# PSUM budget rework: placement of the sign scratch output and of the scaled-quarter buffers in the GNN residual layernorm kernel

A Trainium2 kernel in raw Bass, reviewed for correctness before it was run.

## The reference

~~~python
import numpy as np
import jax
import jax.numpy as jnp
def _softmax(x, axis=-1):
    return jax.nn.softmax(x, axis=axis)
def _gelu(x):
    return jax.nn.gelu(x, approximate=True)
def _silu(x):
    return jax.nn.silu(x)
def _sigmoid(x):
    return jax.nn.sigmoid(x)
def _layernorm(x, axis=-1, eps=1e-05):
    m = jnp.mean(x, axis=axis, keepdims=True)
    v = jnp.var(x, axis=axis, keepdims=True)
    return (x - m) / jnp.sqrt(v + eps)
def _scatter_add(tgt, idx, src, axis=0):
    return tgt.at[idx].add(src)
def _segment_sum(src, seg, n):
    return jax.ops.segment_sum(src, seg, n)
kernel_name = 'mk_adj_resnorm_d1_adj_r2_c579a3'
def setup_inputs(seed: int=0):
    np.random.seed(seed)
    _w = jnp.asarray
    def _rec_inputs():
        import jax
        import jax.numpy as jnp
        _gk = jax.random.key(seed)
        x = -0.0002928 + 1 * jax.random.normal(jax.random.fold_in(_gk, 1), (4096, 256), jnp.float32)
        _a = jax.random.bernoulli(jax.random.fold_in(_gk, 2), 0.00195312, (4096, 4096))
        _a = jnp.logical_or(_a, jnp.swapaxes(_a, -1, -2))
        _a = jnp.logical_or(_a, jnp.eye(4096, dtype=bool))
        _af = _a.astype(jnp.float32)
        _af = _af * jax.random.uniform(jax.random.fold_in(_gk, 3), (4096, 4096), jnp.float32, 0.05, 5.41998)
        adj = _af
        return (x, adj)
    x, adj = _rec_inputs()
    def _L0_gnn_setup():
        import jax, jax.numpy as jnp
        import numpy as np
        N = 4096
        D = 256
        EPS = 1e-12
        key = jax.random.key(seed)
        k1, k2 = jax.random.split(key)
        cur = jax.random.normal(k1, (N, D), dtype=jnp.float32)
        incidence_m = jax.random.normal(k2, (N, N), dtype=jnp.float32)
        return {'cur': cur, 'incidence_m': incidence_m}
    _L0_gnn_all = _L0_gnn_setup()
    _L0_gnn_in = {k: v for k, v in _L0_gnn_all.items() if k in ()}
    del _L0_gnn_all
    return {'x': x, 'adj': adj}
def reference(x, adj):
    import jax
    import jax.numpy as jnp
    def _L0_gnn_ref(cur, incidence_m):
        import jax, jax.numpy as jnp
        import numpy as np
        N = 4096
        D = 256
        EPS = 1e-12
        mask = incidence_m > 0
        head = jax.lax.stop_gradient(mask.astype(incidence_m.dtype))
        head = head / jnp.maximum(jnp.sqrt(jnp.sum(head * head, axis=-1, keepdims=True)), EPS)
        inc = incidence_m + head
        edge_fea = inc @ cur
        edge_degree = jnp.sum(inc, axis=-1, keepdims=True)
        return edge_fea / edge_degree
    x = _layernorm(x + _L0_gnn_ref(x, adj), axis=-1)
    return x
_drawn_inputs = setup_inputs
def setup_inputs(seed=0):
    import zlib
    import numpy as np
    out = dict(_drawn_inputs(seed))
    spreads = {}
    factors = {}
    for name, (base, spread) in spreads.items():
        noise = np.random.default_rng([zlib.crc32(name.encode()), seed]).standard_normal(out[name].shape)
        drawn = base * np.exp(spread * noise) if base else spread * noise
        out[name] = jnp.asarray(drawn.astype(out[name].dtype))
    for name, factor in factors.items():
        out[name] = (out[name] * factor).astype(out[name].dtype)
    return out
~~~

## The kernel before

This version passed the check below.

~~~python
import concourse.bass as bass
from concourse import mybir
from contextlib import ExitStack
def gnn_resnorm_kernel(nc: bass.Bass, x: bass.AP, adj: bass.AP, out: bass.AP):
    fp32 = mybir.dt.float32
    fp32r = mybir.dt.float32r
    bf16 = mybir.dt.bfloat16
    ALU = mybir.AluOpType
    ACT = mybir.ActivationFunctionType
    P = 128
    N, D = x.shape
    TILES = N // P
    SQ = 32
    G = P // SQ
    COLS = N // G
    B = COLS // SQ
    NATIVE = 6
    SPLIT = B - NATIVE
    EPS = 1e-5
    SIGN_SCALE = 2.0 ** 60
    SIGN_BIAS = -2.0 ** -90
    FOUR_DMAS = 16 * G
    PORT_ORDER = [0, 2, 1, 3]
    adj_v = adj.rearrange("(t q r) (g c) -> t g r q c", q=G, r=SQ, g=G)
    x_v = x.rearrange("(g b j) d -> g j b d", g=G, j=SQ)
    x_rows = x.rearrange("(t p) d -> t p d", p=P)
    out_rows = out.rearrange("(t p) d -> t p d", p=P)
    ctx = ExitStack()
    with ctx:
        def sb(name, shape, dt):
            return ctx.enter_context(nc.sbuf_tensor(name, shape, dt))
        def pb(name, shape, dt):
            return ctx.enter_context(nc.psum_tensor(name, shape, dt))
        def sem(name):
            return ctx.enter_context(nc.semaphore(name))
        raw = sb("raw", [P, 2, G, COLS], fp32)
        inc = sb("inc", [P, G, COLS], fp32)
        incT = sb("incT", [P, 2, B, G, SQ], fp32)
        x_split = sb("x_split", [P, SPLIT, 2, D], fp32r)
        x_native = sb("x_native", [P, NATIVE, D], fp32)
        inc_split0 = sb("inc_split0", [P, 2, SPLIT, G, SQ], fp32r)
        with nc.sbuf_tensor("x_stage", [P, SPLIT, D], fp32) as x_stage:
            pass
        inc_split1 = sb("inc_split1", [P, 2, SPLIT, G, SQ], fp32r)
        inc_split = [inc_split0, inc_split1]
        rows = sb("rows", [P, 7, D], fp32)
        xres = rows[:, 0:2, :]
        y_main = rows[:, 2, :]
        y = rows[:, 3:5, :]
        result = rows[:, 5:7, :]
        sign_out = sb("sign_out", [P, COLS], mybir.dt.int32)
        part_sums = sb("part_sums", [P, 2, 2, G], fp32)
        count = sb("count", [P, 2, G], fp32)
        norm = sb("norm", [P, 2, G], fp32)
        half = sb("half", [P, G], fp32)
        minus_half = sb("minus_half", [P, 1], fp32)
        sign_bias = sb("sign_bias", [P, 1], fp32)
        table_load = sb("table_load", [P, 1], fp32)
        quad_sum = sb("quad_sum", [P, P], fp32)
        own_quarter = sb("own_quarter", [P, G], fp32)
        deg_pick = sb("deg_pick", [P, G], fp32)
        deg = sb("deg", [P, 1], fp32)
        rdeg = sb("rdeg", [P, 1], fp32)
        stats = sb("stats", [P, 6], fp32)
        stats_seen = sb("stats_seen", [P, 1], fp32)
        mean_var = sb("mean_var", [P, 2, 2], fp32)
        var_eps = sb("var_eps", [P, 2], fp32)
        rstd = sb("rstd", [P, 2], fp32)
        scaled = [pb(f"scaled{i}", [P, COLS], fp32) for i in range(2)]
        edge = [pb(f"edge{i}", [P, 512], fp32) for i in range(2)]
        sums = [pb(f"sums{i}", [P, 512], fp32) for i in range(2)]
        first_sums = [sums[0], sums[1], edge[0], edge[1]]
        raw_in = [[sem(f"raw_in{s}{k}") for k in range(G)] for s in range(2)]
        x_in = [sem(f"x_in{i}") for i in range(4)]
        x_native_in = sem("x_native_in")
        x_hi_by_act = sem("x_hi_by_act")
        x_lo_by_pool = sem("x_lo_by_pool")
        x_lo_by_dve = sem("x_lo_by_dve")
        xres_in = [sem(f"xres_in{s}") for s in range(2)]
        consts_ready = sem("consts_ready")
        const_step = sem("const_step")
        signs_ready = sem("signs_ready")
        first_summed = sem("first_summed")
        first_count = sem("first_count")
        first_norm = sem("first_norm")
        summed = sem("summed")
        count_ready = sem("count_ready")
        norm_ready = sem("norm_ready")
        scaled_ready = sem("scaled_ready")
        inc_ready = sem("inc_ready")
        incT_ready = sem("incT_ready")
        hi_by_act = sem("hi_by_act")
        hi_by_pool = sem("hi_by_pool")
        lo_by_pool = sem("lo_by_pool")
        native_done = sem("native_done")
        edge_ready = sem("edge_ready")
        dve_step = sem("dve_step")
        y_ready = sem("y_ready")
        var_ready = sem("var_ready")
        rstd_ready = sem("rstd_ready")
        result_ready = sem("result_ready")
        stored = [sem(f"stored{s}") for s in range(2)]
        block = ctx.enter_context(nc.Block())
        PAIRS = TILES // 2
        FIRST_SPLIT = 2
        X_AT = [0, 7, 14, 20, SPLIT]
        X_LO_POOL = [0, 1]
        X_LO_DVE = [2, 3]
        ACT_HI = [0, 3]
        POOL_HI = [1, 2]
        def x_part(c, h):
            return x_split[:, X_AT[c]:X_AT[c + 1], h, :]
        def x_staged(c):
            return x_stage[:, X_AT[c]:X_AT[c + 1], :]
        def hi_of(s, q):
            return inc_split[s][:, 0, :, q, :]
        def lo_of(s, q):
            return inc_split[s][:, 1, :, q, :]
        def steps_to(t):
            return 5 * t - FIRST_SPLIT if t >= FIRST_SPLIT else 4 * t
        def load_piece(eng, t, s, k, g):
            eng.dma_start(raw[SQ * g:SQ * (g + 1), s, k, :], adj_v[t, g, :, k, :]).then_inc(raw_in[s][k], 16)
        @block.sync
        def _(sp):
            def load_quarter(t, s, k, reuse):
                if reuse:
                    sp.wait_ge(inc_ready, G * t - 2 * G + k + 1)
                for g in PORT_ORDER:
                    load_piece(sp, t, s, k, g)
            def load_residual(t, s, reuse):
                if reuse:
                    sp.wait_ge(y_ready, t - 1)
                sp.dma_start(xres[:, s, :], x_rows[t]).then_inc(xres_in[s], 16)
            def store(t, s):
                sp.wait_ge(result_ready, t + 1)
                sp.dma_start(out_rows[t], result[:, s, :]).then_inc(stored[s], 16)
            for k in range(G):
                for g in (0, 1):
                    load_piece(sp, 0, 0, k, g)
            for g in PORT_ORDER:
                sp.dma_start(x_native[SQ * g:SQ * (g + 1), :, :], x_v[g, :, SPLIT:B, :]).then_inc(x_native_in, 16)
            for k in range(G):
                load_quarter(1, 1, k, False)
            for c in range(4):
                for g in PORT_ORDER:
                    sp.dma_start(x_stage[SQ * g:SQ * (g + 1), X_AT[c]:X_AT[c + 1], :],
                                 x_v[g, :, X_AT[c]:X_AT[c + 1], :]).then_inc(x_in[c], 16)
            for s in range(2):
                load_residual(s, s, False)
            for s in range(2):
                for k in range(G):
                    load_quarter(2 + s, s, k, True)
            with sp.Fori(2, PAIRS) as u:
                for s in range(2):
                    t = 2 * u + s
                    for k in range(G):
                        load_quarter(t, s, k, True)
                    store(t - 4, s)
                    load_residual(t - 2, s, True)
            for s in range(2):
                store(TILES - 4 + s, s)
                load_residual(TILES - 2 + s, s, True)
            for s in range(2):
                store(TILES - 2 + s, s)
            for s in range(2):
                sp.wait_ge(stored[s], 16 * PAIRS)
        @block.scalar
        def _(act):
            def sign_quarter(t, s, u, q, first=False, reuse=True):
                act.wait_ge(raw_in[s][q], (u + 1) * FOUR_DMAS)
                if not first:
                    act.wait_ge(signs_ready, G * t + q)
                if q == 0 and reuse:
                    act.wait_ge(summed, t - 2)
                nc.scalar.activation(sign_out[:, :], raw[:, s, q, :], ACT.Sign, scale=SIGN_SCALE,
                                     bias=sign_bias[:, 0:1], accum_out=part_sums[:, s, 1, q:q + 1]).then_inc(signs_ready, 1)
            def scale_quarter(t, s, q, first=False):
                if first:
                    act.wait_ge(first_norm, q + 1)
                elif q == 0:
                    act.wait_ge(norm_ready, t)
                if not first or q >= 2:
                    act.wait_ge(inc_ready, G * t + q - 1)
                nc.scalar.mul(scaled[q % 2][:, :], raw[:, s, q, :], norm[:, s, q:q + 1]).then_inc(scaled_ready, 1)
            def round_quarter(t, s, q, reuse=True, staged=False):
                if reuse:
                    act.wait_ge(edge_ready, t - 1)
                if staged:
                    act.wait_ge(x_lo_by_pool, len(X_LO_POOL))
                    act.wait_ge(x_lo_by_dve, len(X_LO_DVE))
                act.wait_ge(incT_ready, G * t + q + 1)
                nc.scalar.copy(hi_of(s, q), incT[:, s, 0:SPLIT, q, :]).then_inc(hi_by_act, 1)
            def split_x_hi(c):
                act.wait_ge(x_in[c], FOUR_DMAS)
                nc.scalar.copy(x_part(c, 0), x_staged(c)).then_inc(x_hi_by_act, 1)
            def tile(t, s, u, signs1=True, signs2=True, reuse=True, staged=False):
                scale_quarter(t, s, 2)
                if signs1:
                    sign_quarter(t + 1, 1 - s, u + s, 2)
                    sign_quarter(t + 1, 1 - s, u + s, 3)
                round_quarter(t, s, 0, reuse, staged)
                scale_quarter(t, s, 3)
                if signs2:
                    sign_quarter(t + 2, s, u + 1, 0)
                if signs1:
                    scale_quarter(t + 1, 1 - s, 0)
                if signs2:
                    sign_quarter(t + 2, s, u + 1, 1)
                if signs1:
                    scale_quarter(t + 1, 1 - s, 1)
                round_quarter(t, s, 3, reuse, staged)
            for k in range(G):
                for g in (2, 3):
                    load_piece(act, 0, 0, k, g)
            act.wait_ge(consts_ready, 1)
            nc.scalar.activation(table_load[:, :], sign_bias[:, :], ACT.Sign)
            sign_quarter(0, 0, 0, 0, first=True, reuse=False)
            sign_quarter(0, 0, 0, 1, reuse=False)
            scale_quarter(0, 0, 0, first=True)
            sign_quarter(0, 0, 0, 2, reuse=False)
            scale_quarter(0, 0, 1, first=True)
            sign_quarter(0, 0, 0, 3, reuse=False)
            scale_quarter(0, 0, 2, first=True)
            scale_quarter(0, 0, 3, first=True)
            for q in range(G):
                sign_quarter(1, 1, 0, q, reuse=False)
            for q in range(G):
                scale_quarter(1, 1, q)
            for c in range(4):
                split_x_hi(c)
            for q in range(G):
                sign_quarter(2, 0, 1, q, reuse=False)
            scale_quarter(2, 0, 0)
            scale_quarter(2, 0, 1)
            sign_quarter(3, 1, 1, 0)
            sign_quarter(3, 1, 1, 1)
            tile(2, 0, 1, reuse=False)
            tile(3, 1, 1, staged=True)
            with act.Fori(2, PAIRS - 1) as u:
                tile(2 * u, 0, u)
                tile(2 * u + 1, 1, u)
            tile(TILES - 2, 0, PAIRS - 1, signs2=False)
            tile(TILES - 1, 1, PAIRS - 1, signs1=False, signs2=False)
        @block.gpsimd
        def _(pool):
            nc.gpsimd.memset(quad_sum[:, :], 0.0).then_inc(const_step, 1)
            nc.gpsimd.memset(half[:, :], 0.5)
            nc.gpsimd.memset(minus_half[:, :], -0.5)
            nc.gpsimd.memset(sign_bias[:, :], SIGN_BIAS)
            nc.gpsimd.memset(own_quarter[:, :], 0.0).then_inc(const_step, 1)
            pool.wait_ge(const_step, 2)
            for g in range(G):
                v = quad_sum[:, :].rearrange("p (g j) -> p g j", g=G)
                nc.gpsimd.affine_select(out=v, in_=v, compare_op=ALU.not_equal, fill=0.5, base=-SQ * g,
                                        pattern=[[0, G], [-1, SQ]], channel_multiplier=1).then_inc(const_step, 1)
                pool.wait_ge(const_step, 3 + g)
            for g in range(G):
                last = nc.gpsimd.memset(own_quarter[SQ * g:SQ * (g + 1), g:g + 1], 2.0)
            last.then_inc(consts_ready, 1)
            def norm_of(t, s):
                pool.wait_ge(count_ready, t)
                nc.gpsimd.tensor_tensor(norm[:, s, :], count[:, s, :], half[:, :], ALU.pow).then_inc(norm_ready, 1)
            def rstd_of(t, s):
                pool.wait_ge(var_ready, t + 1)
                nc.gpsimd.tensor_tensor(rstd[:, s:s + 1], var_eps[:, s:s + 1], minus_half[:, :],
                                        ALU.pow).then_inc(rstd_ready, 1)
            def low_quarter(t, s, q, reuse=False, behind=None):
                if reuse:
                    pool.wait_ge(edge_ready, t - 1)
                if behind is not None:
                    pool.wait_ge(incT_ready, G * t + behind + 1)
                t_split = t - FIRST_SPLIT
                if q in ACT_HI:
                    pool.wait_ge(hi_by_act, len(ACT_HI) * t_split + ACT_HI.index(q) + 1)
                else:
                    pool.wait_ge(hi_by_pool, len(POOL_HI) * t_split + POOL_HI.index(q) + 1)
                nc.gpsimd.tensor_tensor(lo_of(s, q), incT[:, s, 0:SPLIT, q, :], hi_of(s, q).bitcast(fp32),
                                        ALU.subtract).then_inc(lo_by_pool, 1)
            def round_quarter(t, s, q):
                nc.gpsimd.tensor_scalar(hi_of(s, q), incT[:, s, 0:SPLIT, q, :], 1.0, 1.0,
                                        ALU.mult, ALU.mult).then_inc(hi_by_pool, 1)
            def split_x_lo(c):
                pool.wait_ge(x_hi_by_act, c + 1)
                nc.gpsimd.tensor_tensor(x_part(c, 1), x_staged(c), x_part(c, 0).bitcast(fp32),
                                        ALU.subtract).then_inc(x_lo_by_pool, 1)
            def tile(t, s, reuse=True, staged=False, more=True):
                if more:
                    norm_of(t + 1, 1 - s)
                if staged:
                    pool.wait_ge(x_hi_by_act, len(X_AT) - 1)
                    pool.wait_ge(x_lo_by_dve, len(X_LO_DVE))
                low_quarter(t, s, 0, reuse, behind=1)
                round_quarter(t, s, 1)
                rstd_of(t - 2, s)
                low_quarter(t, s, 1, behind=2)
                round_quarter(t, s, 2)
                low_quarter(t, s, 2)
                low_quarter(t, s, 3)
            for q in range(G):
                pool.wait_ge(first_count, q + 1)
                nc.gpsimd.tensor_tensor(norm[:, 0, q:q + 1], count[:, 0, q:q + 1], half[:, 0:1],
                                        ALU.pow).then_inc(first_norm, 1)
            norm_of(1, 1)
            for c in X_LO_POOL:
                split_x_lo(c)
            norm_of(2, 0)
            tile(2, 0, reuse=False)
            tile(3, 1, staged=True)
            with pool.Fori(2, PAIRS - 1) as u:
                tile(2 * u, 0)
                tile(2 * u + 1, 1)
            tile(TILES - 2, 0)
            tile(TILES - 1, 1, more=False)
            for s in range(2):
                rstd_of(TILES - 2 + s, s)
        @block.vector
        def _(dve):
            def split_x_lo(c):
                dve.wait_ge(x_hi_by_act, c + 1)
                nc.vector.tensor_tensor(x_part(c, 1), x_staged(c), x_part(c, 0).bitcast(fp32),
                                        ALU.subtract).then_inc(x_lo_by_dve, 1)
            def first_count_of(q):
                dve.wait_ge(first_summed, q + 1)
                nc.vector.tensor_scalar(count[:, 0, q:q + 1], first_sums[q][:, 0:1], float(N // 2), 1.0,
                                        ALU.add, ALU.max).then_inc(first_count, 1)
            def count_of(t, s):
                dve.wait_ge(summed, t)
                nc.vector.tensor_scalar(count[:, s, :], sums[s][:, G:2 * G], float(N // 2), 1.0,
                                        ALU.add, ALU.max).then_inc(count_ready, 1)
            def inc_quarter(t, s, q, reuse=True, reuse_deg=True):
                if reuse:
                    dve.wait_ge(incT_ready, G * t - G + q + 1)
                if reuse_deg and q == 0:
                    dve.wait_ge(summed, t)
                dve.wait_ge(scaled_ready, G * t + q + 1)
                nc.vector.scalar_tensor_tensor(inc[:, q, :], raw[:, s, q, :], 0.0, scaled[q % 2][:, :],
                                               ALU.is_gt, ALU.add,
                                               accum_out=part_sums[:, s, 0, q:q + 1]).then_inc(inc_ready, 1)
            def transpose_quarter(t, s, q, slot_split=True, reuse_slot=True):
                if q == 0:
                    if slot_split:
                        dve.wait_ge(lo_by_pool, G * (t - FIRST_SPLIT) - G)
                    elif reuse_slot:
                        dve.wait_ge(edge_ready, t - 1)
                    if slot_split:
                        dve.wait_ge(native_done, t - 1 - FIRST_SPLIT)
                dve.wait_ge(inc_ready, G * t + q + 1)
                nc.vector.transpose(incT[:, s, :, q, :],
                                    inc[:, q, :].rearrange("p (b j) -> p b j", j=SQ)).then_inc(incT_ready, 1)
            def residual(t, s, u, native=False):
                def step(ins):
                    ins.then_inc(dve_step, 1)
                def after(k):
                    dve.wait_ge(dve_step, steps_to(t) + k - (1 if native and k > 2 else 0))
                dve.wait_ge(summed, t + 2)
                step(nc.vector.scalar_tensor_tensor(deg_pick[:, :], sums[s][:, 0:G], 1.0, own_quarter[:, :],
                                                    ALU.mult, ALU.mult, accum_out=deg[:, :]))
                yield
                after(1)
                step(nc.vector.reciprocal(rdeg[:, :], deg[:, :]))
                yield
                dve.wait_ge(edge_ready, t + 1)
                dve.wait_ge(xres_in[s], 16 * (u + 1))
                after(2)
                if native:
                    nc.vector.scalar_tensor_tensor(y[:, s, :], edge[s][:, 0:D], rdeg[:, :], xres[:, s, :],
                                                   ALU.mult, ALU.add).then_inc(y_ready, 1)
                else:
                    step(nc.vector.scalar_tensor_tensor(y_main[:, :], edge[s][:, D:2 * D], rdeg[:, :], xres[:, s, :],
                                                        ALU.mult, ALU.add))
                    yield
                    after(3)
                    nc.vector.scalar_tensor_tensor(y[:, s, :], edge[s][:, 0:D], rdeg[:, :], y_main[:, :],
                                                   ALU.mult, ALU.add).then_inc(y_ready, 1)
                yield
                dve.wait_ge(y_ready, t + 1)
                step(nc.vector.bn_stats(stats[:, :], y[:, s, :]))
                yield
                after(4)
                nc.vector.tensor_copy(stats_seen[:, :], stats[:, 0:1])
                step(nc.vector.bn_aggr(mean_var[:, s, :], stats[:, :]))
                yield
                after(5)
                nc.vector.tensor_scalar(var_eps[:, s:s + 1], mean_var[:, s, 1:2], EPS, None,
                                        ALU.add).then_inc(var_ready, 1)
                yield
            def normalise(t, s, u, reuse):
                dve.wait_ge(rstd_ready, t + 1)
                if reuse:
                    dve.wait_ge(stored[s], 16 * u)
                nc.vector.tensor_scalar(result[:, s, :], y[:, s, :], mean_var[:, s, 0:1], rstd[:, s:s + 1],
                                        ALU.subtract, ALU.mult).then_inc(result_ready, 1)
            def tile(t, s, u, native=False, slot_split=True, norm_before=True, reuse_result=True, more=True):
                steps = residual(t - 2, s, u - 1, native)
                inc_quarter(t, s, 0)
                next(steps, None)
                if norm_before:
                    normalise(t - 3, 1 - s, u - 2 + s, reuse_result)
                inc_quarter(t, s, 1)
                next(steps, None)
                transpose_quarter(t, s, 0, slot_split)
                next(steps, None)
                inc_quarter(t, s, 2)
                next(steps, None)
                if more:
                    count_of(t + 1, 1 - s)
                transpose_quarter(t, s, 1, slot_split)
                next(steps, None)
                inc_quarter(t, s, 3)
                next(steps, None)
                transpose_quarter(t, s, 2, slot_split)
                next(steps, None)
                transpose_quarter(t, s, 3, slot_split)
            first_count_of(0)
            first_count_of(1)
            inc_quarter(0, 0, 0, False, False)
            first_count_of(2)
            transpose_quarter(0, 0, 0, False, False)
            inc_quarter(0, 0, 1, False, False)
            first_count_of(3)
            transpose_quarter(0, 0, 1, False, False)
            inc_quarter(0, 0, 2, False, False)
            transpose_quarter(0, 0, 2, False, False)
            inc_quarter(0, 0, 3, False, False)
            transpose_quarter(0, 0, 3, False, False)
            count_of(1, 1)
            for q in range(G):
                inc_quarter(1, 1, q, True, False)
                transpose_quarter(1, 1, q, False, False)
            for c in X_LO_DVE:
                split_x_lo(c)
            count_of(2, 0)
            tile(2, 0, 1, native=True, slot_split=False, norm_before=False)
            tile(3, 1, 1, native=True, slot_split=False, reuse_result=False)
            tile(4, 0, 2, reuse_result=False)
            tile(5, 1, 2)
            with dve.Fori(3, PAIRS - 1) as u:
                tile(2 * u, 0, u)
                tile(2 * u + 1, 1, u)
            tile(TILES - 2, 0, PAIRS - 1)
            tile(TILES - 1, 1, PAIRS - 1, more=False)
            normalise(TILES - 3, 1, PAIRS - 2, True)
            for s in range(2):
                for _ in residual(TILES - 2 + s, s, PAIRS - 1):
                    pass
                normalise(TILES - 2 + s, s, PAIRS - 1, True)
        @block.tensor
        def _(pe):
            def sum_first(q):
                pe.wait_ge(signs_ready, q + 1)
                nc.tensor.matmul(first_sums[q][:, 0:1], quad_sum[:, :], part_sums[:, 0, 1, q:q + 1],
                                 start=True, stop=True).then_inc(first_summed, 1)
            def sum_signs(t, s):
                pe.wait_ge(signs_ready, G * t + G)
                nc.tensor.matmul(sums[s][:, G:2 * G], quad_sum[:, :], part_sums[:, s, 1, :],
                                 start=True, stop=True).then_inc(summed, 1)
            def sum_quadrants(t, s, reuse=True, signs=True, first=False):
                pe.wait_ge(incT_ready, G * t + G)
                if signs:
                    pe.wait_ge(signs_ready, G * t + 3 * G)
                if first:
                    pe.wait_ge(first_count, G)
                else:
                    pe.wait_ge(count_ready, t)
                if reuse:
                    pe.wait_ge(dve_step, steps_to(t - 2) + 1)
                nc.tensor.matmul(sums[s][:, 0:2 * G], quad_sum[:, :],
                                 part_sums[:, s, :, :].rearrange("p k q -> p (k q)"),
                                 start=True, stop=True).then_inc(summed, 1)
            def native_matmul(s, b, x_of_b, start, stop):
                return nc.tensor.matmul(edge[s][:, 0:D], incT[:, s, b, :, :].rearrange("p q j -> p (q j)"), x_of_b,
                                        start=start, stop=stop)
            def native_tile(t, s, middle):
                pe.wait_ge(incT_ready, G * t + G)
                if t == 0:
                    pe.wait_ge(x_native_in, FOUR_DMAS)
                for n in range(NATIVE):
                    if n in middle:
                        middle[n]()
                    native_matmul(s, SPLIT + n, x_native[:, n, :], n == 0, False)
                for b in range(SPLIT):
                    if t == 0 and b in X_AT:
                        pe.wait_ge(x_in[X_AT.index(b)], FOUR_DMAS)
                    if NATIVE + b in middle:
                        middle[NATIVE + b]()
                    last = native_matmul(s, b, x_stage[:, b, :], False, b == SPLIT - 1)
                return last
            def native_products(t, s, signs):
                pe.wait_ge(incT_ready, G * t + G)
                pe.wait_ge(y_ready, t - 1)
                for n in range(NATIVE):
                    last = native_matmul(s, SPLIT + n, x_native[:, n, :], n == 0, False)
                    if n == SUMS_AT:
                        sum_quadrants(t, s, signs=signs)
                last.then_inc(native_done, 1)
            def split_products(t, s, first):
                pe.wait_ge(lo_by_pool, G * (t - FIRST_SPLIT) + G)
                if first:
                    pe.wait_ge(x_lo_by_pool, len(X_LO_POOL))
                    pe.wait_ge(x_lo_by_dve, len(X_LO_DVE))
                for b in range(SPLIT):
                    for c0, c1 in ((0, D), (D, 2 * D)) if b == 0 else ((0, 2 * D),):
                        nc.tensor.matmul(edge[s][:, c0:c1], inc_split[s][:, 0, b, :, :].rearrange("p q j -> p (q j)"),
                                         x_split[:, b, :, :].rearrange("p h d -> p (h d)")[:, c0:c1],
                                         start=False, stop=False)
                    last = nc.tensor.matmul(edge[s][:, D:2 * D], inc_split[s][:, 1, b, :, :].rearrange("p q j -> p (q j)"),
                                            x_split[:, b, 0, :], start=False, stop=(b == SPLIT - 1))
                last.then_inc(edge_ready, 1)
            SUMS_AT = 3
            def tile(t, s, signs=True, first=False):
                native_products(t, s, signs)
                split_products(t, s, first)
            pe.wait_ge(consts_ready, 1)
            for q in range(G):
                sum_first(q)
            native_tile(0, 0, {3: lambda: sum_signs(1, 1)}).then_inc(edge_ready, 1)
            native_tile(1, 1, {12: lambda: sum_quadrants(0, 0, reuse=False, first=True),
                               26: lambda: sum_quadrants(1, 1, reuse=False)}).then_inc(edge_ready, 1)
            tile(2, 0, first=True)
            tile(3, 1)
            with pe.Fori(2, PAIRS - 1) as u:
                for s in range(2):
                    tile(2 * u + s, s)
            tile(TILES - 2, 0, signs=False)
            tile(TILES - 1, 1, signs=False)
_INS = ["x", "adj"]
def kernel(**inputs):
    import numpy as _np
    import concourse.bacc as _bacc
    from concourse import mybir as _mybir
    from concourse.bass_utils import run_bass_kernel_spmd as _run
    nc = _bacc.Bacc("TRN2", target_bir_lowering=False, num_devices=1)
    arrays, args = {}, []
    for name in _INS:
        a = _np.ascontiguousarray(inputs[name])
        arrays[f"in_{name}_dram"] = a
        args.append(nc.dram_tensor(f"in_{name}_dram", a.shape, _mybir.dt.from_np(a.dtype), kind="ExternalInput").ap())
    shape = inputs["x"].shape
    args.append(nc.dram_tensor("out_0_dram", shape, _mybir.dt.float32, kind="ExternalOutput").ap())
    gnn_resnorm_kernel(nc, *args)
    r = _run(nc, [arrays], core_ids=[0])
    return r.results[0]["out_0_dram"]
~~~

## The change

The Sign activation on ScalarE needs only its accumulated row sums, so its full-width output is scratch. The change moves that scratch from SBUF to PSUM, which is the nearer port for ScalarE, to shorten the sign passes and free 4 KiB per partition of SBUF. To make room in the eight PSUM banks, the scaled-quarter staging area is reduced from two allocations to one, and both indices of `scaled` name it. The engine programs and semaphore protocol stay as they were.

~~~diff
--- before.py
+++ after.py
@@ -47,9 +47,9 @@
         xres = rows[:, 0:2, :]
         y_main = rows[:, 2, :]
         y = rows[:, 3:5, :]
         result = rows[:, 5:7, :]
-        sign_out = sb("sign_out", [P, COLS], mybir.dt.int32)
+        sign_out = pb("sign_out", [P, COLS], mybir.dt.int32)
         part_sums = sb("part_sums", [P, 2, 2, G], fp32)
         count = sb("count", [P, 2, G], fp32)
         norm = sb("norm", [P, 2, G], fp32)
         half = sb("half", [P, G], fp32)
@@ -65,9 +65,9 @@
         stats_seen = sb("stats_seen", [P, 1], fp32)
         mean_var = sb("mean_var", [P, 2, 2], fp32)
         var_eps = sb("var_eps", [P, 2], fp32)
         rstd = sb("rstd", [P, 2], fp32)
-        scaled = [pb(f"scaled{i}", [P, COLS], fp32) for i in range(2)]
+        scaled = [pb(f"scaled{i}", [P, COLS], fp32) for i in range(1)]*2
         edge = [pb(f"edge{i}", [P, 512], fp32) for i in range(2)]
         sums = [pb(f"sums{i}", [P, 512], fp32) for i in range(2)]
         first_sums = [sums[0], sums[1], edge[0], edge[1]]
         raw_in = [[sem(f"raw_in{s}{k}") for k in range(G)] for s in range(2)]
~~~

## The check

The check is the build for the chip, then a run in the instruction-level simulator with its race detector on. The run must end, and the outputs must be finite and agree with the reference within bounds. The ways it can end:

A. it passes
B. a data race: two accesses to the same memory (SBUF, PSUM or DRAM) that nothing orders, a PSUM bank conflict among them
C. a semaphore race: a wait that different increments can meet, or an increment or clear that is not ordered with a wait and can change what the wait sees
D. deadlock or hang: instructions wait on each other for ever, whether the build finds the cycle, the simulator stops, or the run times out
E. NaN or inf turns up in an output or on the way
F. wrong values: finite, but they differ from the reference by more than the check allows
G. a read of memory that was never written or still holds another tile's data, or an access out of bounds
H. the build refuses the kernel: no space, an operand or instruction that the hardware rules do not allow, or a check of the builder such as low-precision accumulation
I. the chip stops the program with an error

## The review, before the run

**PSUM space.** `COLS` is 1024, so a [128, 1024] 4-byte tensor takes 4 KiB per partition, or two banks. Before: two `scaled` (4 banks) + two `edge` + two `sums` = 8. After: `sign_out` 2 + `scaled` 2 + 2 + 2 = 8. It fits exactly.

**sign_out in PSUM.** Only ScalarE writes it and nobody reads it. Each write after the first waits for the previous one through `act.wait_ge(signs_ready, G * t + q)`. The dtype is int32; the Trainium skill's "PSUM — Partial Sum Buffer" allows 4-byte ScalarE writes there. `accum_out` still goes to `part_sums` in SBUF. Safe.

**scaled: least trust.** `[pb(...) for i in range(1)]*2` repeats one tensor, so `scaled[q % 2]` is the same two banks for every quarter. ScalarE writes it in `scale_quarter`. VectorE reads it in `inc_quarter`, which increments `inc_ready`. The write-after-read guard is unchanged: `act.wait_ge(inc_ready, G * t + q - 1)`.

The value `4t + q - 1` says that quarter `q-2` has been consumed. That was right for two alternating buffers. With one buffer, the previous quarter `q-1` must be consumed, which needs `4t + q`. The guard is one short everywhere, and the first two quarters have no guard at all (`if not first or q >= 2`).

Prologue:
- `scale_quarter(0, 0, 1, first=True)` waits only for `first_norm >= 2`. That follows `first_count_of(1)`, which VectorE issues before `inc_quarter(0, 0, 0)`. The intervening sign pass waits on `raw_in` and `signs_ready` only. Nothing orders this write after VectorE's read of quarter 0.
- `scale_quarter(0, 0, 2)` waits for `inc_ready >= 1` and `first_norm >= 3`. VectorE issues the count behind that norm before `inc_quarter(0, 0, 1)`, so the read of quarter 1 is unordered with this write.
- `scale_quarter(0, 0, 3)` waits for `inc_ready >= 2` and `first_norm >= 4`. The count behind that norm is issued after `inc_quarter(0, 0, 1)`. VectorE then has a transpose and `inc_quarter(0, 0, 2)` still to run. ScalarE can overwrite quarter 2 before or during its read.

Steady state, t = 2, q = 3: the wait is `inc_ready >= 10`, but the read of quarter 2 is increment 11. An indirect edge exists through `round_quarter(t, s, 0)`, which waits for `incT_ready >= 4t + 1`. VectorE's order is inc 0, inc 1, transpose 0, inc 2, so that edge covers only inc 0 and inc 1. Inc 2 (1024 elements, over 1 µs at 0.96 GHz) starts about when ScalarE starts an 832-element copy. The next scale can then hit the tail of the read. Q = 0 of a tile likewise waits for `4t - 1`, which leaves quarter 3 of the tile before unprotected.

This is an unordered ScalarE write against a VectorE read of the same bytes and banks. On the chip the same overlap is also a bank collision under the PSUM rules. The values would suffer too: `inc` could combine the mask of quarter 2 with scaled data of quarter 3. The race detector should object first.

**scaled, the other direction.** `dve.wait_ge(scaled_ready, G * t + q + 1)` still orders each read after its own write.

**Semaphore counts.** No wait or increment changed, and no new increment can meet an old wait. No deadlock is introduced.

**edge and sums.** They keep separate one-bank allocations; `first_sums` aliasing and the start flags are untouched.

**SBUF.** `sign_out` was allocated after `inc_split1`, so the deliberate overlap of `x_stage` and `inc_split1` does not move. The later tensors only shift down.

**Uninitialised reads.** `scaled` is written before its first read, and `sign_out` is never read.

**Numerics.** The arithmetic is unchanged apart from the race.

**Repair.** Wait for `inc_ready >= G * t + q` before every scale except the very first. This closes the race at the cost of overlap.

Chances: A 2%, B 92%, C 1%, D 1%, E 0.5%, F 2%, G 0.5%, H 0.8%, I 0.2%.

Forecast: B.

## The result

The version failed with a data race.

~~~text
PsumBankConflict: PSUM bank conflict (core 0): Activation WRITE(scaled0) and the earlier DVE READ(scaled0) both use PSUM bank 2, partitions 0-31, and nothing orders them: the earlier instruction is DVE instruction #3 and engine Activation is only synchronized with DVE instructions through #2. Two engines may not access one 2048-byte PSUM bank within the same 32-partition quadrant at the same time, reads included and whether or not their bytes overlap (here partitions 0-127 on DVE and 0-127 on Activation): the bank is one single-ported RAM per partition and the hardware does not arbitrate. On trn2 the NEFF runs to completion and NRT reports TRAINIUM_NC_ERROR_TYPE_PSUM_COLLISION (NRT_EXEC_COMPLETED_WITH_ERR, code 1004), a colliding read can return corrupted data and a colliding Activation or DVE write is mostly dropped; measured for every pairing of a PE write, an Activation read or write and a DVE read or write in one block, clean across quadrants and across banks. Order the two with a semaphore wait, or put them on different banks. (neuron-cc's scheduler fences such pairs, in a pass concourse does not run; Tile serializes the accesses to each PSUM bank.)
Prior Instruction I-870 : DVE TensorScalarPtr wait:S[scaled_ready]>=1 out=[dt.float32@inc_set:[[4096, 128], [1, 1024]], dt.float32@part_sums_set:[[16, 128], [1, 1]]] in=[dt.float32@raw_set:[[8192, 128], [1, 1024]], 0, dt.float32@scaled0_set:[[1024, 128], [1, 1024]]] op0=AluOpType.is_gt reverse0=False op1=AluOpType.add reverse1=False apply_transpose=False is_tensor_scalar_addr=False is_scalar_tensor_tensor=True is_tensor_tensor_scan=False negate_second_output=False  update:S[inc_ready]++1
Current Instruction I-406 : ACT Activation wait:S[first_norm]>=2 out=[dt.float32@scaled0_set:[[1024, 128], [1, 1024]]] in=[dt.float32@raw_set+1024:[[8192, 128], [1, 1024]], 0, dt.float32@norm_set+1:[[8, 128], [1, 1]], 0] func=ActivationFunctionType.Identity  update:S[scaled_ready]++1
~~~

## The repair

A later version passed the same check. Against the failing version:

~~~diff
--- before.py
+++ after.py
@@ -48,7 +48,7 @@
         y_main = rows[:, 2, :]
         y = rows[:, 3:5, :]
         result = rows[:, 5:7, :]
-        sign_out = pb("sign_out", [P, COLS], mybir.dt.int32)
+        sign_out = sb("sign_out", [P, COLS], fp32)
         part_sums = sb("part_sums", [P, 2, 2, G], fp32)
         count = sb("count", [P, 2, G], fp32)
         norm = sb("norm", [P, 2, G], fp32)
@@ -66,7 +66,7 @@
         mean_var = sb("mean_var", [P, 2, 2], fp32)
         var_eps = sb("var_eps", [P, 2], fp32)
         rstd = sb("rstd", [P, 2], fp32)
-        scaled = [pb(f"scaled{i}", [P, COLS], fp32) for i in range(1)]*2
+        scaled = [pb(f"scaled{i}", [P, COLS], fp32) for i in range(2)]
         edge = [pb(f"edge{i}", [P, 512], fp32) for i in range(2)]
         sums = [pb(f"sums{i}", [P, 512], fp32) for i in range(2)]
         first_sums = [sums[0], sums[1], edge[0], edge[1]]
~~~

## Which parts matter

Each of these was run through the same check:

- only the part of the repair at lines 51 to 51 (from `sign_out = pb("sign_out", [P, COLS], mybir.dt.int32)`) of the failing version: failed with a data race, as before
- only the part of the repair at lines 69 to 69 (from `scaled = [pb(f"scaled{i}", [P, COLS], fp32) for i in range(1)]*2`) of the failing version: was refused by the build ("AssertionError: ran out of PSUM while allocating tensor sums0 (dt.float32[128, 512]) /   line 540, in kernel: gnn_resnorm_kernel(nc, *args) /   line 71, in gnn_resnorm_kernel: sums = [pb(f"sums{i}", [P, 512], fp32) for i in range(2)]")

## Why

**The fault.** The line `scaled = [pb(f"scaled{i}", [P, COLS], fp32) for i in range(1)]*2` builds one tensor and lists it twice. `scaled[0]` and `scaled[1]` are therefore the same bytes, so `scaled[q % 2]` no longer alternates. The waits around it were not changed and still assume two buffers.

The guard in `scale_quarter` is `act.wait_ge(inc_ready, G * t + q - 1)`, skipped when `first` is set and q is 0 or 1. Quarter j of tile t makes `inc_ready` equal to 4t + j + 1. The wait therefore proves that quarter q-2 has been read. With one buffer it must prove quarter q-1, which needs `G * t + q`.

**How the message comes about.** Count VectorE's compute instructions from the start of its block.

- #1 is `first_count_of(0)`.
- #2 is `first_count_of(1)`.
- #3 is `inc_quarter(0, 0, 0, False, False)`, which reads `scaled[0]`. Its printed wait, `S[scaled_ready]>=1`, agrees.

On ScalarE, `scale_quarter(0, 0, 1, first=True)` is the current instruction. It waits for `S[first_norm]>=2`, reads `raw` at offset 1024 and `norm` at +1, and writes `scaled0`. Because q is 1 and `first` is set, it has no `inc_ready` wait.

`first_norm` reaches 2 when GpSimd has waited for `first_count` at 2, which is VectorE #2. So the strongest edge into ScalarE ends at #2 and leaves the read in #3 unordered. The tool says exactly this: "engine Activation is only synchronized with DVE instructions through #2". The intervening `sign_quarter(0, 0, 0, 2, reuse=False)` waits only on `raw_in` and `signs_ready`, which add no later VectorE edge.

Bank 2 fits the allocation order: `sign_out` takes banks 0 and 1, and the one `scaled` tensor takes 2 and 3. The report is a bank conflict, but here the bytes overlap as well.

**What the repair does.** Restoring `range(2)` without `*2` gives the two quarters separate banks again. Quarter 1 no longer touches what #3 reads, and the wait for quarter q-2 is again the right one. This is a cure, since the overlapping access itself is gone.

The part runs divide the work:

- Returning only `sign_out` to SBUF still failed with a data race. Its place in PSUM did not cause the race.
- Restoring only the two `scaled` tensors was refused: "ran out of PSUM while allocating tensor sums0". `sign_out` 2 + `scaled` 4 + `edge` 2 already fill all eight banks.

So the `scaled` line removes the race, and the `sign_out` line makes room for it. Both are needed together. The change of `sign_out` from int32 to fp32 has nothing to do with it, because the version before the change passed with int32 in SBUF.

**Not settled.** The check stopped at the first conflict, so later unordered pairs are derived from code only. Whether `sign_out` in PSUM with one `scaled` tensor would pass under a stricter wait, `inc_ready >= G * t + q`, is not run.

## On a chip

Yes, if the two accesses overlap in time: by the tool message and the Trainium skill's "PSUM — Partial Sum Buffer", the run completes with status 1004 and colliding reads can return wrong data. The tool message adds that a colliding ScalarE write is mostly dropped, but by the skill page a write that collided only with a read, as here, landed intact. Even without a cycle-level collision, the code would let quarter 1's scaled values replace quarter 0's before VectorE has read them. How often the accesses overlap on a chip is not shown.

## The review in hindsight

The review was right, and its first prologue item is the reported pair. The deciding step was to see that `*2` repeats one tensor, and then to evaluate the guard in numbers: "The value `4t + q - 1` says that quarter `q-2` has been consumed." Following `first_norm >= 2` back to `first_count_of(1)`, which VectorE issues before `inc_quarter(0, 0, 0)`, gave the same missing edge that the tool prints.

One later claim was too broad: "Q = 0 of a tile likewise waits for `4t - 1`, which leaves quarter 3 of the tile before unprotected." For t = 1 and t = 2 the `norm_ready` wait covers it. `count_of(1, 1)` and `count_of(2, 0)` come after every `inc_quarter` of the tile before in VectorE's order. From t = 3 the claim holds as far as that path goes, because in VectorE's `tile` the count for the next tile, `count_of(t + 1, 1 - s)`, is issued before `inc_quarter(t, s, 3)`. This did not affect the forecast.

## What to carry to other kernels

When a change reduces the number of buffers behind an index such as `q % 2`, recompute every reuse wait: the threshold that protected quarter q-2 must now protect quarter q-1, and a quarter after the first that needed no wait may now need one. Multiplying a Python list of tensors makes aliases, not allocations. When moving a scratch tensor into PSUM, count all eight banks first, and treat any buffer given up to make the count fit as a change to synchronisation.
